# A change to a kernel

A Trainium2 kernel in raw Bass. Each change is traced through the code before it is run; then its result is given, and at the end why.

## The inputs

From the reference program:

~~~python
kernel_name = 'mk_perceiver_d1_seqx_r8_3b9205'
~~~

The reference program's inputs, by name, type and shape:

~~~text
x: float32 [32, 64, 512]
ctx_4096: float32 [32, 128, 512]
L0_xattn_Wq_d: float32 [512, 64]
L0_xattn_W_qk: float32 [64, 512]
L0_xattn_Wkv_d: float32 [512, 32]
L0_xattn_Wv_u: float32 [32, 512]
L0_attn_Wqkv: float32 [512, 384]
L0_attn_bqkv: float32 [384]
L0_attn_Wo: float32 [128, 512]
L0_attn_bo: float32 [512]
L0_ffn_weight: float32 [512, 512]
L0_ffn_hadamard: float32 [512, 512]
~~~

## The kernel

This version passes the check below. Parts that the changes do not touch are left out, as marked.

~~~python
from contextlib import ExitStack
import numpy as np
import concourse.bass as bass
from concourse import mybir
F32 = mybir.dt.float32
BF16 = mybir.dt.bfloat16
ALU = mybir.AluOpType
ACT = mybir.ActivationFunctionType
AX = mybir.AxisListType
P = 128
B, SQ, SKV, E = 32, 64, 128, 512
PAIRS = B // 2
EC = E // P
NH, LAT = 16, 32
LQ = E // 8
D2 = E // 4
EPS = 1e-5
ROUND = 1.5 * 2.0 ** 23
QMAX, QMIN, FLOOR = 7.0, -8.0, 1e-5
LOOP = (2, 6)
def perceiver_kernel(nc, x_rows, x_cols, ctx_cols, wq_d, w_qk, wkv_d, wv_u, wqkv, bqkv, wo, bo, weight, hadamard, out):
    with ExitStack() as ctx:
        def sb(name, shape, dt=F32):
            return ctx.enter_context(nc.sbuf_tensor(name, shape, dt))
        def sem(name):
            return ctx.enter_context(nc.semaphore(name))
        wq_raw = sb("wq_raw", [P, EC, LQ])
        wq_c = sb("wq_c", [P, EC, LQ])
        wkv_s = sb("wkv_s", [P, EC, LAT])
# ... lines 30 to 44 left out
        w_scale = sb("w_scale", [P, EC])
        w_half = sb("w_half", [P, EC])
        w_nhalf = sb("w_nhalf", [P, EC])
        w_wide = sb("w_wide", [P, EC, P])
# ... lines 49 to 55 left out
        xt = sb("xt", [P, 2, EC, P])
        ct = sb("ct", [P, 2, EC, 2 * SKV])
# ... lines 58 to 62 left out
        lat = sb("lat", [P, P + 2 * SKV])
# ... lines 64 to 106 left out
        prod = sb("prod", [P, E])
        res = sb("res", [P, 2, E])
        ps = ctx.enter_context(nc.psum_tensor("ps", [P, 8, 512], F32))
        B1, B2, B3, B4 = 4, 5, 6, 7
        def alone(i):
            return isinstance(i, int) and i <= 0
        def query_bank(i):
            return B2 if isinstance(i, int) and i == 0 else 0
        qit_bank = ps[:, B4, :].bitcast(BF16)[:, 0:E]
        ld_w = {k: sem("ld_" + k) for k in ("wq", "wkv", "wqk", "wv", "wqkv", "b", "wo", "w", "had")}
        ld_xt = [sem(f"ld_xt{i}") for i in range(2)]
        ld_ct = [sem(f"ld_ct{i}") for i in range(2)]
        ld_xr = [sem(f"ld_xr{i}") for i in range(2)]
        res_free = [sem(f"res_free{i}") for i in range(2)]
        last_stored = sem("last_stored")
        (consts_set, ident_set, zero_wv, mean_made, wq_ready, wabs_done, wscale_done, whalf_done, neg_done,
         tern_done, ternt_made, ternt_read, fold_made, wide_done, row_made, row_read, cb_made, const_ready, bvw_done,
         hmean_made, hmean_read, had_ready, half_int, half_prod, half_res) = [sem(n) for n in (
            "consts_set", "ident_set", "zero_wv", "mean_made", "wq_ready", "wabs_done", "wscale_done", "whalf_done",
            "neg_done", "tern_done", "ternt_made", "ternt_read", "fold_made", "wide_done", "row_made", "row_read",
            "cb_made", "const_ready", "bvw_done", "hmean_made", "hmean_read", "had_ready", "half_int", "half_prod",
            "half_res")]
        made = {k: sem("made_" + k) for k in (
            "lat", "qt", "ckv", "ckvk", "s", "pt", "u", "xo", "x2t", "qk", "v", "s2", "p2t", "o2t", "wo", "x3t", "had", "qit", "int")}
        read = {k: sem("read_" + k) for k in (
            "lat", "qt", "ckv", "ckvk", "pt", "u", "xo", "x2t", "qk", "v", "p2t", "o2t", "wo", "x3t", "had", "qit", "int")}
# ... lines 133 to 136 left out
        def after(eng, s, pair, per=1):
            if isinstance(pair, int) and pair < 0:
                return
            eng.wait_ge(s, (pair + 1) * per)
        def pipeline(body):
            def at(i):
                body(i, i // 2, i % 2, 0 <= i + 1 < PAIRS, 0 <= i < PAIRS, 0 <= i - 1 < PAIRS, 0 <= i - 2 < PAIRS)
            for i in range(-1, 2 * LOOP[0]):
                at(i)
            return at
        def looped(eng, body):
            at = pipeline(body)
            with eng.Fori(*LOOP) as j:
                body(j * 2, j, 0, True, True, True, True)
                body(j * 2 + 1, j, 1, True, True, True, True)
            for i in range(2 * LOOP[1], PAIRS + 2):
                at(i)
# ... lines 154 to 156 left out
            def load_queries(pair, par):
                sp.dma_start(xt[:, par], x_cols[bass.ds(pair, 1)].rearrange("o p c t -> (o p) c t")).then_inc(ld_xt[par], 16)
            def load_context(pair, par):
                sp.dma_start(ct[:, par], ctx_cols[bass.ds(pair, 1)].rearrange("o p c t -> (o p) c t")).then_inc(ld_ct[par], 16)
            def load_rows(pair, par):
                after(sp, read["xo"], pair - 2)
                sp.dma_start(xr[:, par], x_rows[bass.ds(pair, 1)].rearrange("o p e -> (o p) e")).then_inc(ld_xr[par], 16)
            def store(pair, par):
                after(sp, done["res"], pair)
                sp.dma_start(out[bass.ds(pair, 1)].rearrange("o p e -> (o p) e"), res[:, par]).then_inc(res_free[par], 16)
# ... lines 167 to 214 left out
        def _(pool):
# ... lines 216 to 228 left out
            def hadamard_centred():
                pool.wait_ge(hmean_read, 1)
                pool.wait_ge(done["nmx"], 3)
                for c in range(EC):
                    nc.gpsimd.tensor_tensor(had_s[:, c], had_s[:, c], had_mean[:], ALU.subtract).then_inc(had_ready, 1)
            def body(i, k, par, front, cross, self_, quant):
                if isinstance(i, int) and i == 1:
                    hadamard_centred()
                if self_:
                    after(pool, done["aux2"], i - 1)
                    after(pool, done["x2n"], i - 2)
                    after(pool, made["x2t"], i - 2)
                    nc.gpsimd.tensor_tensor(rstd2[:], aux2[:, 0:1], power[:], ALU.pow).then_inc(done["rstd2"], 1)
                    pool.wait_ge(consts_set, 3)
                    after(pool, done["rstd2"], i - 1)
                    nc.gpsimd.tensor_scalar(x2n[:], x2[:], aux2[:, 1:2], rstd2[:], ALU.add, ALU.mult)\
                        .then_inc(done["x2n"], 1)
                if quant:
                    after(pool, done["aux3"], i - 2)
                    after(pool, done["step"], i - 3)
                    nc.gpsimd.tensor_tensor(rstd3[:], aux3[:], power[:], ALU.pow).then_inc(done["rstd3"], 1)
                    pool.wait_ge(consts_set, 3)
                    after(pool, done["rstd3"], i - 2)
                    nc.gpsimd.tensor_scalar(floor3[:], aux3[:], rstd3[:], FLOOR, ALU.mult, ALU.mult)\
                        .then_inc(done["floor3"], 1)
                if self_:
                    if isinstance(i, int) and i == 1:
                        pool.wait_ge(const_ready, 1)
                    after(pool, read["wo"], i - 2)
                    nc.gpsimd.tensor_tensor(x2b[:], x2[:], const_row[:], ALU.add).then_inc(done["x2b"], 1)
                if front:
                    after(pool, done["aux1"], i + 1)
                    nc.gpsimd.tensor_tensor(qk_scale[:], aux1[:], power[:], ALU.pow).then_inc(done["qk_scale"], 1)
                if quant and not (isinstance(i, int) and i == PAIRS + 1):
                    after(pool, read["int"], i - 2)
                    pool.wait_ge(res_free[par], k * 16)
                    nc.gpsimd.tensor_tensor(res[:, par], prod[:], x3[:, par], ALU.add).then_inc(done["res"], 1)
            looped(pool, body)
        @block.scalar
        def _(act):
            def copy(dst, src):
                return nc.scalar.activation(dst, src, ACT.Copy)
            def body(i, k, par, front, cross, self_, quant):
                def exps(h0, h1):
                    for h in range(h0, h1):
                        last = nc.scalar.activation(prob[:, h, :], ps[:, h // 4, (h % 4) * P:(h % 4) * P + P], ACT.Exp,
                                                    bias=nmx[:, h:h + 1], scale=qk_scale[:])
                    return last
                def q_copy(slot, bank):
                    copy(q_t[:, slot], ps[:, bank, :].rearrange("p (c b q) -> p b c q", c=EC, b=2)).then_inc(read["qt"], 1)
                def pt_copy(r):
                    after(act, made["pt"], i * 4 + r)
                    copy(prob_t[:, r, :, :], ps[:, r, :].rearrange("p (c t) -> p c t", c=EC)).then_inc(read["pt"], 1)
                def latents():
                    after(act, made["lat"], i + 1)
                    cols = slice(0 if alone(i) or par == 1 else P, P + 2 * SKV)
                    copy(lat[:, cols], ps[:, B2, cols]).then_inc(read["lat"], 1)
                def x2_turned():
                    after(act, made["x2t"], i - 1)
                    copy(x2t[:], ps[:, B2, :].rearrange("p (c t) -> p c t", c=EC)).then_inc(read["x2t"], 1)
                def ternary_copy(half, bank):
                    act.wait_ge(ternt_made, half + 1)
                    copy(tern_t[:, :, 2 * half * P:2 * (half + 1) * P],
                         ps[:, bank, :].bitcast(BF16).rearrange("p (c o) -> p c o", c=EC)).then_inc(ternt_read, 1)
                if isinstance(i, int) and i == 0:
                    latents()
                if cross:
                    after(act, done["nmx"], i * 2)
                    exps(0, 6)
                if quant:
                    after(act, made["x3t"], i - 2)
                    after(act, made["had"], i - 3)
                    for h in range(2):
                        copy(x3t[:, 2 * h:2 * h + 2], ps[:, B3, 2 * h * P:(2 * h + 2) * P].rearrange("p (c t) -> p c t", c=2))\
                            .then_inc(read["x3t"], 1)
                if cross:
                    exps(6, 8).then_inc(done["exp"], 1)
                if front and not (isinstance(i, int) and i == 0):
                    latents()
                if cross:
                    after(act, done["nmx"], i * 2 + 1)
                    exps(8, 11)
                if self_ and not (isinstance(i, int) and i == 1):
                    x2_turned()
                if cross:
                    exps(11, 16).then_inc(done["exp"], 1)
# ... lines 315 to 317 left out
                if isinstance(i, int) and i == 1:
                    x2_turned()
                    pt_copy(2)
                    pt_copy(3)
                    act.wait_ge(made["qt"], 3)
                    q_copy(0, 0)
                if self_:
                    after(act, made["qk"], i - 1)
                    if isinstance(i, int) and i == 1:
                        act.wait_ge(ld_w["b"], 64)
                    nc.scalar.activation(q2[:], ps[:, B1, 0:P], ACT.Identity, bias=b_qkv[:, 0:1])
                    nc.scalar.activation(k2[:], ps[:, B1, P:2 * P], ACT.Identity, bias=b_qkv[:, 1:2])\
                        .then_inc(read["qk"], 1)
                    after(act, made["v"], i - 1)
                    copy(v2[:], ps[:, B2, 0:P]).then_inc(read["v"], 1)
                if front and par == 1 and not alone(i) and not (isinstance(i, int) and i == 1):
                    act.wait_ge(made["qt"], k + 3)
                    q_copy(0, 0)
                if isinstance(i, int) and i == 2:
                    ternary_copy(1, 0)
                if cross and not (isinstance(i, int) and i == 1):
                    pt_copy(2)
                    pt_copy(3)
                if isinstance(i, int) and i == 0:
                    act.wait_ge(hmean_made, 1)
                    copy(had_mean[:], ps[:, B3, :]).then_inc(hmean_read, 1)
                if isinstance(i, int) and i == -1:
                    after(act, made["qt"], i + 1)
# ... lines 346 to 353 left out
                if front and not (isinstance(i, int) and i == 0):
                    after(act, made["ckv"], i + 1)
                    copy(ckv[:, 1 - par], ps[:, B1, 0:2 * SKV]).then_inc(read["ckv"], 1)
                if self_:
                    after(act, made["p2t"], i - 1)
                    copy(p2t[:], ps[:, B3, 0:P]).then_inc(read["p2t"], 1)
                if cross:
                    after(act, made["u"], i)
                    after(act, made["xo"], i - 1)
                    copy(u_t[:], ps[:, B2, :].rearrange("p (c t) -> p c t", c=EC)).then_inc(read["u"], 1)
                if isinstance(i, int) and i == 1:
                    ternary_copy(0, B4)
                if self_:
                    after(act, made["o2t"], i - 1)
                    after(act, made["wo"], i - 2)
                    copy(o2t[:], ps[:, B3, 0:P]).then_inc(read["o2t"], 1)
                if front:
                    after(act, made["ckvk"], i + 1)
                    copy(ckv_k[:], ps[:, B1, 0:2 * P].rearrange("p (b l) -> p b l", b=2)[:, :, 0:LAT])\
                        .then_inc(read["ckvk"], 1)
                if isinstance(i, int) and i == 1:
                    act.wait_ge(row_made, 1)
                    copy(scale_row[:], ps[:, B4, :]).then_inc(row_read, 1)
            looped(act, body)
        @block.vector
        def _(dve):
            V = nc.vector
            dve.wait_ge(mean_made, 1)
            dve.wait_ge(ld_w["wq"], 16)
            V.tensor_tensor(wq_c[:], wq_raw[:], ps[:, B4, 0:LQ].unsqueeze(1).to_broadcast([P, EC, LQ]),
                            ALU.subtract).then_inc(wq_ready, 1)
            dve.wait_ge(ident_set, 4)
            V.tensor_reduce(fold[:], ident[:].rearrange("p (r l) -> p l r", r=4), AX.X, ALU.add).then_inc(fold_made, 1)
            dve.wait_ge(fold_made, 1)
            V.tensor_copy(fold4[:], fold[:].unsqueeze(1).to_broadcast([P, 4, LAT])).then_inc(fold_made, 1)
            def weight_sizes():
                dve.wait_ge(ld_w["w"], 16)
                for c in range(EC):
                    V.tensor_reduce(w_abs[:, c:c + 1], w_rows[:, c, :], AX.X, ALU.add, apply_absolute_value=True)\
                        .then_inc(wabs_done, 1)
            def weight_scales():
                dve.wait_ge(wabs_done, EC)
                V.tensor_scalar(w_scale[:], w_abs[:], 1.0 / E, FLOOR, ALU.mult, ALU.max).then_inc(wscale_done, 1)
                dve.wait_ge(wscale_done, 1)
                V.tensor_scalar(w_half[:], w_scale[:], 0.5, None, ALU.mult)
                V.tensor_scalar(w_nhalf[:], w_scale[:], -0.5, None, ALU.mult).then_inc(whalf_done, 1)
            def output_bias():
                dve.wait_ge(cb_made, 1)
                V.tensor_tensor(const_row[:], ps[:, B4, :], bo_row[:], ALU.add).then_inc(const_ready, 1)
            def ternary(c):
                dve.wait_ge(whalf_done, 1)
                if c:
                    dve.wait_ge(tern_done, c)
                V.tensor_scalar(w_neg[:], w_rows[:, c, :], w_nhalf[:, c:c + 1], None, ALU.is_lt).then_inc(neg_done, 1)
                dve.wait_ge(neg_done, c + 1)
                V.scalar_tensor_tensor(tern[:, c, :], w_rows[:, c, :], w_half[:, c:c + 1], w_neg[:], ALU.is_gt,
                                       ALU.subtract).then_inc(tern_done, 1)
            def body(i, k, par, front, cross, self_, quant):
                first = isinstance(i, int)
                def largest(pair, half):
                    h = slice(8 * half, 8 * half + 8)
                    V.tensor_reduce(mx[:, h], ps[:, 2 * half:2 * half + 2, :].rearrange("p r (c k) -> p (r c) k", c=EC),
                                    AX.X, ALU.max).then_inc(done["mx"], 1)
                    after(dve, done["qk_scale"], pair)
                    dve.wait_ge(done["mx"], pair * 2 + 1 + half)
                    V.tensor_scalar(nmx[:, h], mx[:, h], qk_scale[:], -1.0, ALU.mult, ALU.mult).then_inc(done["nmx"], 1)
                def sums(half):
                    h = slice(8 * half, 8 * half + 8)
                    dve.wait_ge(done["exp"], i * 2 + 1 + half)
                    V.tensor_reduce(sum_a[:, h], prob[:, h, :], AX.X, ALU.add).then_inc(done["sum"], 1)
                def row_variance():
                    dve.wait_ge(ld_xr[1 - par], (k + par + 1) * 16)
                    after(dve, made["lat"], i + 1)
                    V.bn_stats(stat1[:], xr[:, 1 - par]).then_inc(done["stat1"], 1)
                    dve.wait_ge(ld_w["wq"], 16)
                    after(dve, done["stat1"], i + 1)
                    V.bn_aggr(mv1[:], stat1[:]).then_inc(done["mv1"], 1)
                def row_scale():
                    after(dve, done["mv1"], i + 1)
                    after(dve, done["qk_scale"], i)
                    V.tensor_scalar(aux1[:], mv1[:, 1:2], EPS, float(LAT), ALU.add, ALU.mult).then_inc(done["aux1"], 1)
                def second_query():
                    dve.wait_ge(made["qt"], k + 3)
                    V.tensor_copy(q_t[:, 1], ps[:, 1, :].rearrange("p (c b q) -> p b c q", c=EC, b=2)).then_inc(read["qt"], 1)
                def second_max():
                    after(dve, made["s2"], i - 1)
                    V.tensor_reduce(mx2[:], ps[:, B3, 0:SQ], AX.X, ALU.max).then_inc(done["mx2"], 1)
                    after(dve, done["mx2"], i - 1)
                    V.tensor_scalar(nmx2[:], mx2[:], -float(D2) ** -0.5, None, ALU.mult).then_inc(done["nmx2"], 1)
                if self_:
# ... lines 444 to 451 left out
                    V.tensor_tensor(x2[:], xm[:].rearrange("p h d -> p (h d)"), xr[:, 1 - par], ALU.add)\
                        .then_inc(read["xo"], 1)
                    after(dve, read["xo"], i - 1)
                    V.bn_stats(stat2[:], x2[:]).then_inc(done["stat2"], 1)
                    dve.wait_ge(ld_w["wq"], 16)
                    after(dve, done["stat2"], i - 1)
                    V.bn_aggr(mv2[:], stat2[:]).then_inc(done["mv2"], 1)
                    after(dve, done["mv2"], i - 1)
                    V.tensor_scalar(aux2[:, 1:2], mv2[:, 0:1], -1.0, None, ALU.mult)
                    V.tensor_scalar(aux2[:, 0:1], mv2[:, 1:2], EPS, None, ALU.add).then_inc(done["aux2"], 1)
                if cross and not (first and i == 1):
                    largest(i, 1)
                if first and i == 0:
                    dve.wait_ge(made["qt"], 2)
                    V.tensor_copy(q_t[:, 1], ps[:, B2, :].rearrange("p (c b q) -> p b c q", c=EC, b=2)).then_inc(read["qt"], 1)
                    dve.wait_ge(made["ckv"], 2)
                    V.tensor_copy(ckv[:, 1], ps[:, B1, 0:2 * SKV]).then_inc(read["ckv"], 1)
                    sums(0)
                    dve.wait_ge(made["pt"], 1)
                    V.tensor_copy(prob_t[:, 0, :, :], ps[:, 0, :].rearrange("p (c t) -> p c t", c=EC)).then_inc(read["pt"], 1)
                    dve.wait_ge(ld_w["b"], 64)
                    V.tensor_copy(bv_wide[:], b_qkv[:, 2:3].to_broadcast([P, P])).then_inc(bvw_done, 1)
                    row_variance()
                    dve.wait_ge(done["exp"], 2)
                    row_scale()
                    sums(1)
                    weight_sizes()
                    weight_scales()
                    dve.wait_ge(made["s"], 2)
                    largest(1, 0)
                    largest(1, 1)
                if first and i == 1:
                    output_bias()
                    dve.wait_ge(done["rsum"], 1)
                    sums(0)
                    ternary(0)
                    sums(1)
                    second_query()
                    ternary(1)
                    row_variance()
                    row_scale()
                    second_max()
                    ternary(2)
                    V.tensor_copy(w_wide[:], w_scale[:].unsqueeze(2).to_broadcast([P, EC, P])).then_inc(wide_done, 1)
                if quant:
                    after(dve, read["wo"], i - 2)
                    V.bn_stats(stat3[:], x3[:, par]).then_inc(done["stat3"], 1)
                    dve.wait_ge(ld_w["wq"], 16)
                    after(dve, done["stat3"], i - 2)
                    V.bn_aggr(mv3[:], stat3[:]).then_inc(done["mv3"], 1)
                    after(dve, done["mv3"], i - 2)
                    after(dve, done["floor3"], i - 3)
                    V.tensor_scalar(aux3[:], mv3[:, 1:2], EPS, None, ALU.add).then_inc(done["aux3"], 1)
                    after(dve, made["had"], i - 2)
                    V.tensor_reduce(amax[:], ps[:, B4, :], AX.X, ALU.max, apply_absolute_value=True)\
                        .then_inc(done["amax"], 1)
                    if first and i == 2:
                        ternary(3)
                    after(dve, done["amax"], i - 2)
                    after(dve, done["floor3"], i - 2)
                    after(dve, done["qscale"], i - 3)
                    V.tensor_scalar(step_raw[:], amax[:], floor3[:], 1.0 / QMAX, ALU.max, ALU.mult)\
                        .then_inc(done["step"], 1)
                    after(dve, done["step"], i - 2)
                    V.reciprocal(qinv[:], step_raw[:]).then_inc(done["qinv"], 1)
                    after(dve, done["qinv"], i - 2)
                    V.tensor_scalar(z[:], ps[:, B4, :], qinv[:], ROUND, ALU.mult, ALU.add).then_inc(read["had"], 1)
                    after(dve, read["had"], i - 2)
                    V.tensor_scalar(qi[:], z[:], ROUND, QMAX, ALU.subtract, ALU.min).then_inc(done["qi"], 1)
# ... lines 521 to 546 left out
                if quant:
                    after(dve, read["int"], i - 3)
                    V.tensor_scalar(qscale[:], step_raw[:], rstd3[:], None, ALU.mult).then_inc(done["qscale"], 1)
                if front and not (first and i == 0):
                    after(dve, made["s"], i + 1)
                    largest(i + 1, 0)
                if quant:
                    if not (isinstance(i, int) and i == PAIRS + 1):
                        after(dve, made["int"], i - 2)
                    after(dve, done["qscale"], i - 2)
                    after(dve, done["res"], i - 3)
                    if isinstance(i, int) and i == 2:
                        dve.wait_ge(row_read, 1)
# ... lines 560 to 579 left out
            looped(dve, body)
        @block.tensor
        def _(pe):
            def keep_busy(count, bank):
                for _ in range(count):
                    pe.matmul(ps[:, bank, 0:P], mean_w[:], mean_w[:], start=True, stop=True)
            pe.wait_ge(consts_set, 3)
            keep_busy(4, 0)
            pe.wait_ge(ld_w["wq"], 16)
            for c in range(EC):
                mm = pe.matmul(ps[:, B4, 0:LQ], mean_w[:], wq_raw[:, c, :], start=(c == 0), stop=(c == EC - 1))
            mm.then_inc(mean_made, 1)
            keep_busy(1, 0)
            pe.wait_ge(ident_set, 4)
            pe.wait_ge(wq_ready, 1)
            def wide_bias():
                pe.wait_ge(bvw_done, 1)
                pe.wait_ge(ld_w["wo"], 16)
                pe.matmul(ps[:, B4, :], bv_wide[:], wo_s[:], start=True, stop=True).then_inc(cb_made, 1)
            def wide_scale():
                pe.wait_ge(wide_done, 1)
                pe.wait_ge(ternt_read, 1)
                for o in range(EC):
                    mm = pe.transpose(ps[:, B4, o * P:(o + 1) * P], w_wide[:, o, :], ident[:])
                mm.then_inc(row_made, 1)
            def hadamard_mean(c0, c1):
                pe.wait_ge(ld_w["had"], 16)
                for c in range(c0, c1):
                    mm = pe.matmul(ps[:, B3, :], mean_w[:], had_s[:, c, :], start=(c == 0), stop=(c == EC - 1))
                if c1 == EC:
                    mm.then_inc(hmean_made, 1)
            def ternary_transposed(half, bank):
                pe.wait_ge(tern_done, 2 * (half + 1))
                pe.wait_ge(const_ready, 1)
                for c in range(EC):
                    for o in range(2):
                        col = (2 * c + o) * P
                        mm = pe.transpose(ps[:, bank, :].bitcast(BF16)[:, col:col + P],
                                          tern[:, 2 * half + o, c * P:(c + 1) * P], ident_b[:])
                mm.then_inc(ternt_made, 1)
            def body(i, k, par, front, cross, self_, quant):
                first = isinstance(i, int)
                def transposed(r):
                    if r % 2 == 0:
                        pe.wait_ge(done["exp"], i * 2 + r // 2 + 1)
                    for c in range(EC):
                        mm = pe.transpose(ps[:, r, c * P:(c + 1) * P], prob[:, 4 * r + c, :], ident[:])
                    mm.then_inc(made["pt"], 1)
                if self_:
                    after(pe, read["u"], i - 1)
# ... lines 630 to 633 left out
                    for c in range(EC):
                        mm = pe.matmul(ps[:, B1, c * P:(c + 1) * P], u_t[:, c, :], wv_bd[:, c, :], start=True, stop=True)
                    mm.then_inc(made["xo"], 1)
                if quant:
                    if first and i == PAIRS + 1:
# ... lines 639 to 642 left out
                    mm.then_inc(made["x3t"], 1)
                if front and alone(i):
                    pe.wait_ge(ld_xt[1 - par], 16)
                    for h in range(2):
                        for t in range(2):
                            c = 2 * t + h
                            pe.matmul(ps[64 * t:64 * t + 64, B2, 0:P], wq_c[:, c, :], xt[:, 1 - par, c, :],
                                      start=(h == 0), stop=(h == 1))
                elif front and par == 1:
                    for t in range(2):
                        pe.wait_ge(ld_xt[t], (k + 2) * 16)
                    for c in range(EC):
                        for t in range(2):
                            pe.matmul(ps[64 * t:64 * t + 64, B2, 0:P], wq_c[:, c, :], xt[:, t, c, :],
                                      start=(c == 0), stop=(c == EC - 1))
                if front:
                    if first and i == 2:
                        pe.wait_ge(ternt_read, 1)
                    pe.wait_ge(ld_ct[1 - par], (k + par + 1) * 16)
                    if first and i == -1:
                        pe.wait_ge(ld_w["wkv"], 16)
                    for c in range(EC):
                        mm = pe.matmul(ps[32 * c:32 * c + 32, B2, P:P + 2 * SKV], wkv_s[:, c, :], ct[:, 1 - par, c, :],
                                       start=True, stop=True)
                    mm.then_inc(made["lat"], 1)
                if quant:
                    if first and i >= PAIRS:
                        keep_busy(2, 0)
                    after(pe, read["int"], i - 3)
                    if first and i == 2:
                        pe.wait_ge(row_read, 1)
                        pe.wait_ge(had_ready, EC)
                    for c in range(EC):
                        if c % 2 == 0:
                            pe.wait_ge(read["x3t"], (i - 2) * 2 + 1 + c // 2)
                        mm = pe.matmul(ps[:, B4, :], x3t[:, c, :], had_s[:, c, :], start=(c == 0), stop=(c == EC - 1))
                    mm.then_inc(made["had"], 1)
                def projected():
                    if first and i == -1:
                        pe.wait_ge(ld_w["wqk"], 32)
                        pe.wait_ge(fold_made, 2)
                    if alone(i):
                        for c in range(EC):
                            mm = pe.matmul(ps[:, query_bank(i), c * P:(c + 1) * P], wqk2[:, c * P:(c + 1) * P], lat[:, 0:P],
                                           start=True, stop=True)
                        mm.then_inc(made["qt"], 1)
                    pe.matmul(ps[:, B1, 0:2 * SKV], fold4[:].rearrange("p r l -> p (r l)"), lat[:, P:P + 2 * SKV],
                              start=True, stop=True).then_inc(made["ckv"], 1)
                def x2_turned():
                    after(pe, done["x2n"], i - 1)
                    if front:
                        after(pe, read["lat"], i + 1)
                    for c in range(EC):
                        mm = pe.transpose(ps[:, B2, c * P:(c + 1) * P], x2n[:, c * P:(c + 1) * P], ident[:])
                    mm.then_inc(made["x2t"], 1)
                def paired_projection():
                    pe.wait_ge(read["pt"], i * 4 + 2)
                    for c in range(EC):
                        for t in range(2):
                            g = slice(64 * t, 64 * t + 64)
                            mm = pe.matmul(ps[:, t, c * P:(c + 1) * P], wqk2[g, c * P:(c + 1) * P], lat[g, 0:P],
                                           start=True, stop=True)
                    mm.then_inc(made["qt"], 1)
                if self_ and not (first and i == 1):
                    x2_turned()
                if cross:
                    if first and i == 0:
                        keep_busy(4, B4)
                        after(pe, read["lat"], i + 1)
                        projected()
                        hadamard_mean(0, 2)
                    transposed(0)
                    transposed(1)
                if first and i == 0:
                    hadamard_mean(2, EC)
                if first and i == 1:
                    transposed(2)
                    transposed(3)
                    x2_turned()
                    paired_projection()
                if self_:
# ... lines 724 to 733 left out
                    for c in range(EC):
                        mm = pe.matmul(ps[:, B2, 0:P], x2t[:, c, :], wqkv_s[:, c, 2 * P:3 * P],
                                       start=(c == 0), stop=(c == EC - 1))
                    mm.then_inc(made["v"], 1)
                if front and par == 1 and not alone(i) and not (first and i == 1):
                    paired_projection()
                if first and i == 2:
                    pe.wait_ge(read["pt"], i * 4 + 1)
                    ternary_transposed(1, 0)
                if cross and not (first and i == 1):
                    transposed(2)
                    transposed(3)
                if first and i == 0:
                    wide_bias()
                if self_:
                    if first and i == PAIRS:
                        keep_busy(2, 0)
                    after(pe, read["qk"], i - 1)
                    if first and i == 1:
                        pe.wait_ge(hmean_read, 1)
# ... lines 754 to 761 left out
                        keep_busy(10, 0)
                    after(pe, done["qi"], i - 2)
                    for c in range(EC):
                        mm = pe.transpose(qit_bank[:, c * P:(c + 1) * P], qi[:, c * P:(c + 1) * P], ident_b[:])
                    mm.then_inc(made["qit"], 1)
                if front and not (first and i == 0):
                    if first and i == -1:
                        keep_busy(1, 0)
                    after(pe, read["lat"], i + 1)
                    projected()
                    if first and i == -1:
                        keep_busy(2, B3)
                def weighted_sum():
                    pe.wait_ge(read["pt"], i * 4 + 4)
                    after(pe, read["ckvk"], i)
                    if first and i == 0:
                        pe.wait_ge(read["qt"], 2)
                    if self_:
                        after(pe, read["v"], i - 1)
                    for bb in range(2):
                        for r in range(4):
                            mm = pe.matmul(ps[32 * r:32 * r + 32, B2, :].rearrange("p (c t) -> p c t", c=EC)
                                           [:, :, 64 * bb:64 * bb + 64],
                                           ckv_k[:, bb, :],
                                           prob_t[:, r, :, 64 * bb:64 * bb + 64], start=True, stop=True)
                    mm.then_inc(made["u"], 1)
                def scores():
                    if alone(i):
                        after(pe, read["qt"], i + 1)
                    elif par == 1:
                        pe.wait_ge(read["qt"], 2 * k + 4)
                    if first and i == 2:
                        pe.wait_ge(ternt_read, 2)
                    after(pe, read["ckv"], i + 1)
                    if cross:
                        pe.wait_ge(read["pt"], i * 4 + 4)
                    for c in range(EC):
                        for r in range(4):
                            g = slice(32 * r, 32 * r + 32)
                            for bb in range(2):
                                mm = pe.matmul(ps[64 * bb:64 * bb + 64, r, c * P:(c + 1) * P], q_t[g, 1 - par, bb, c, :],
                                               ckv[g, 1 - par, bb * SKV:(bb + 1) * SKV], start=True, stop=True)
                    mm.then_inc(made["s"], 1)
                if first and i == 0:
                    scores()
                if cross:
                    weighted_sum()
                if first and i == 1:
                    ternary_transposed(0, B4)
                if self_:
                    after(pe, done["exp2"], i - 1, 2)
                    pe.transpose(ps[:, B3, 0:P], p2[:], ident[:]).then_inc(made["p2t"], 1)
                if front and not (first and i == 0):
                    scores()
                if self_:
                    after(pe, read["p2t"], i - 1)
                    after(pe, read["v"], i - 1)
                    pe.matmul(ps[:, B3, 0:P], v2[:], p2t[:], start=True, stop=True).then_inc(made["o2t"], 1)
                if front:
                    for bb in range(2):
                        mm = pe.transpose(ps[:, B1, bb * P:(bb + 1) * P], ckv[:, 1 - par, bb * SKV:(bb + 1) * SKV], ident[:])
                    mm.then_inc(made["ckvk"], 1)
                if quant:
                    if first and i == PAIRS + 1:
# ... lines 826 to 845 left out
def kernel(x, ctx_4096, L0_xattn_Wq_d, L0_xattn_W_qk, L0_xattn_Wkv_d, L0_xattn_Wv_u, L0_attn_Wqkv, L0_attn_bqkv,
# ... lines 847 to 860 left out
    for name, a in named:
        a = np.ascontiguousarray(a)
        arrays[name] = a
        args.append(nc.dram_tensor(name, a.shape, mybir.dt.from_np(a.dtype), kind="ExternalInput").ap())
    args.append(nc.dram_tensor("y", (PAIRS, P, E), F32, kind="ExternalOutput").ap())
# ... lines 866 to 869 left out
~~~

## The check

Each version is built for the chip and then run in the instruction-level simulator with its race detector on. The run must end, and the outputs must be finite and agree with the reference within bounds. A version can fail by a data race, a semaphore race, a deadlock, NaN or inf, wrong values, a read of memory that it has not written, or a refusal by the build. The simulator fills memory that was never written with NaN and refuses most reads of bytes that still belong to an earlier tile. The race detector takes semaphore waits and drains, with what follows from them, as order. Queue order serves between TensorE's matmuls and transposes, except in the row-tile case below; on another engine it does not order a compute instruction's write after an earlier compute instruction's read, whatever the distance. It also counts as data races, when nothing orders them, two engines on one PSUM bank and 32-partition quadrant, reads included; two matmuls from different row tiles of one tiling mode into one bank and quadrant; and two Pool instructions in which different Q7 cores both read or both write the same 16 partitions, the cores being counted from each operand's start partition. A wait on an engine's compute instruction covers its earlier compute instructions. Most reads of SBUF or PSUM bytes last written under another tensor's name are refused, padding included.

## Change 1, to the kernel above

~~~diff
--- before.py
+++ after.py
@@ -110,6 +110,8 @@
         B1, B2, B3, B4 = 4, 5, 6, 7
         def alone(i):
             return isinstance(i, int) and i <= 0
+        def context_bank(i):
+            return B3 if isinstance(i, int) and i == -1 else B2
         def query_bank(i):
             return B2 if isinstance(i, int) and i == 0 else 0
         qit_bank = ps[:, B4, :].bitcast(BF16)[:, 0:E]
@@ -119,6 +121,7 @@
         ld_xr = [sem(f"ld_xr{i}") for i in range(2)]
         res_free = [sem(f"res_free{i}") for i in range(2)]
         last_stored = sem("last_stored")
+        xt0_made, xt0_read = sem("xt0_made"), sem("xt0_read")
         (consts_set, ident_set, zero_wv, mean_made, wq_ready, wabs_done, wscale_done, whalf_done, neg_done,
          tern_done, ternt_made, ternt_read, fold_made, wide_done, row_made, row_read, cb_made, const_ready, bvw_done,
          hmean_made, hmean_read, had_ready, half_int, half_prod, half_res) = [sem(n) for n in (
@@ -256,6 +259,9 @@
                         pool.wait_ge(const_ready, 1)
                     after(pool, read["wo"], i - 2)
                     nc.gpsimd.tensor_tensor(x2b[:], x2[:], const_row[:], ALU.add).then_inc(done["x2b"], 1)
+                if isinstance(i, int) and i == 1:
+                    pool.wait_ge(wscale_done, 1)
+                    nc.gpsimd.tensor_copy(w_wide[:], w_scale[:].unsqueeze(2).to_broadcast([P, EC, P])).then_inc(wide_done, 1)
                 if front:
                     after(pool, done["aux1"], i + 1)
                     nc.gpsimd.tensor_tensor(qk_scale[:], aux1[:], power[:], ALU.pow).then_inc(done["qk_scale"], 1)
@@ -280,9 +286,12 @@
                     after(act, made["pt"], i * 4 + r)
                     copy(prob_t[:, r, :, :], ps[:, r, :].rearrange("p (c t) -> p c t", c=EC)).then_inc(read["pt"], 1)
                 def latents():
+                    if isinstance(i, int) and i == -1:
+                        act.wait_ge(xt0_made, 1)
+                        copy(lat[:, 0:P], ps[:, B2, 0:P]).then_inc(xt0_read, 1)
                     after(act, made["lat"], i + 1)
-                    cols = slice(0 if alone(i) or par == 1 else P, P + 2 * SKV)
-                    copy(lat[:, cols], ps[:, B2, cols]).then_inc(read["lat"], 1)
+                    cols = slice(0 if par == 1 and not alone(i) else P, P + 2 * SKV)
+                    copy(lat[:, cols], ps[:, context_bank(i), cols]).then_inc(read["lat"], 1)
                 def x2_turned():
                     after(act, made["x2t"], i - 1)
                     copy(x2t[:], ps[:, B2, :].rearrange("p (c t) -> p c t", c=EC)).then_inc(read["x2t"], 1)
@@ -290,8 +299,6 @@
                     act.wait_ge(ternt_made, half + 1)
                     copy(tern_t[:, :, 2 * half * P:2 * (half + 1) * P],
                          ps[:, bank, :].bitcast(BF16).rearrange("p (c o) -> p c o", c=EC)).then_inc(ternt_read, 1)
-                if isinstance(i, int) and i == 0:
-                    latents()
                 if cross:
                     after(act, done["nmx"], i * 2)
                     exps(0, 6)
@@ -305,6 +312,9 @@
                     exps(6, 8).then_inc(done["exp"], 1)
                 if front and not (isinstance(i, int) and i == 0):
                     latents()
+                if isinstance(i, int) and i == 2:
+                    ternary_copy(0, B1)
+                    ternary_copy(1, B2)
                 if cross:
                     after(act, done["nmx"], i * 2 + 1)
                     exps(8, 11)
@@ -333,8 +343,6 @@
                 if front and par == 1 and not alone(i) and not (isinstance(i, int) and i == 1):
                     act.wait_ge(made["qt"], k + 3)
                     q_copy(0, 0)
-                if isinstance(i, int) and i == 2:
-                    ternary_copy(1, 0)
                 if cross and not (isinstance(i, int) and i == 1):
                     pt_copy(2)
                     pt_copy(3)
@@ -361,8 +369,6 @@
                     after(act, made["u"], i)
                     after(act, made["xo"], i - 1)
                     copy(u_t[:], ps[:, B2, :].rearrange("p (c t) -> p c t", c=EC)).then_inc(read["u"], 1)
-                if isinstance(i, int) and i == 1:
-                    ternary_copy(0, B4)
                 if self_:
                     after(act, made["o2t"], i - 1)
                     after(act, made["wo"], i - 2)
@@ -386,9 +392,9 @@
             V.tensor_reduce(fold[:], ident[:].rearrange("p (r l) -> p l r", r=4), AX.X, ALU.add).then_inc(fold_made, 1)
             dve.wait_ge(fold_made, 1)
             V.tensor_copy(fold4[:], fold[:].unsqueeze(1).to_broadcast([P, 4, LAT])).then_inc(fold_made, 1)
-            def weight_sizes():
+            def weight_sizes(c0, c1):
                 dve.wait_ge(ld_w["w"], 16)
-                for c in range(EC):
+                for c in range(c0, c1):
                     V.tensor_reduce(w_abs[:, c:c + 1], w_rows[:, c, :], AX.X, ALU.add, apply_absolute_value=True)\
                         .then_inc(wabs_done, 1)
             def weight_scales():
@@ -459,6 +465,9 @@
                     after(dve, done["mv2"], i - 1)
                     V.tensor_scalar(aux2[:, 1:2], mv2[:, 0:1], -1.0, None, ALU.mult)
                     V.tensor_scalar(aux2[:, 0:1], mv2[:, 1:2], EPS, None, ALU.add).then_inc(done["aux2"], 1)
+                if first and i == 0:
+                    dve.wait_ge(made["lat"], 2)
+                    V.tensor_copy(lat[:], ps[:, B2, 0:P + 2 * SKV]).then_inc(read["lat"], 1)
                 if cross and not (first and i == 1):
                     largest(i, 1)
                 if first and i == 0:
@@ -475,24 +484,24 @@
                     dve.wait_ge(done["exp"], 2)
                     row_scale()
                     sums(1)
-                    weight_sizes()
-                    weight_scales()
+                    weight_sizes(0, 3)
                     dve.wait_ge(made["s"], 2)
                     largest(1, 0)
+                    weight_sizes(3, EC)
                     largest(1, 1)
                 if first and i == 1:
                     output_bias()
+                    weight_scales()
                     dve.wait_ge(done["rsum"], 1)
                     sums(0)
                     ternary(0)
                     sums(1)
                     second_query()
-                    ternary(1)
                     row_variance()
                     row_scale()
                     second_max()
+                    ternary(1)
                     ternary(2)
-                    V.tensor_copy(w_wide[:], w_scale[:].unsqueeze(2).to_broadcast([P, EC, P])).then_inc(wide_done, 1)
                 if quant:
                     after(dve, read["wo"], i - 2)
                     V.bn_stats(stat3[:], x3[:, par]).then_inc(done["stat3"], 1)
@@ -505,8 +514,6 @@
                     after(dve, made["had"], i - 2)
                     V.tensor_reduce(amax[:], ps[:, B4, :], AX.X, ALU.max, apply_absolute_value=True)\
                         .then_inc(done["amax"], 1)
-                    if first and i == 2:
-                        ternary(3)
                     after(dve, done["amax"], i - 2)
                     after(dve, done["floor3"], i - 2)
                     after(dve, done["qscale"], i - 3)
@@ -550,6 +557,8 @@
                 if front and not (first and i == 0):
                     after(dve, made["s"], i + 1)
                     largest(i + 1, 0)
+                if first and i == 1:
+                    ternary(3)
                 if quant:
                     if not (isinstance(i, int) and i == PAIRS + 1):
                         after(dve, made["int"], i - 2)
@@ -583,8 +592,9 @@
             def keep_busy(count, bank):
                 for _ in range(count):
                     pe.matmul(ps[:, bank, 0:P], mean_w[:], mean_w[:], start=True, stop=True)
+            pe.wait_ge(consts_set, 1)
+            keep_busy(6, 0)
             pe.wait_ge(consts_set, 3)
-            keep_busy(4, 0)
             pe.wait_ge(ld_w["wq"], 16)
             for c in range(EC):
                 mm = pe.matmul(ps[:, B4, 0:LQ], mean_w[:], wq_raw[:, c, :], start=(c == 0), stop=(c == EC - 1))
@@ -598,7 +608,7 @@
                 pe.matmul(ps[:, B4, :], bv_wide[:], wo_s[:], start=True, stop=True).then_inc(cb_made, 1)
             def wide_scale():
                 pe.wait_ge(wide_done, 1)
-                pe.wait_ge(ternt_read, 1)
+                pe.wait_ge(const_ready, 1)
                 for o in range(EC):
                     mm = pe.transpose(ps[:, B4, o * P:(o + 1) * P], w_wide[:, o, :], ident[:])
                 mm.then_inc(row_made, 1)
@@ -610,7 +620,6 @@
                     mm.then_inc(hmean_made, 1)
             def ternary_transposed(half, bank):
                 pe.wait_ge(tern_done, 2 * (half + 1))
-                pe.wait_ge(const_ready, 1)
                 for c in range(EC):
                     for o in range(2):
                         col = (2 * c + o) * P
@@ -646,8 +655,11 @@
                     for h in range(2):
                         for t in range(2):
                             c = 2 * t + h
-                            pe.matmul(ps[64 * t:64 * t + 64, B2, 0:P], wq_c[:, c, :], xt[:, 1 - par, c, :],
-                                      start=(h == 0), stop=(h == 1))
+                            mm = pe.matmul(ps[64 * t:64 * t + 64, B2, 0:P], wq_c[:, c, :], xt[:, 1 - par, c, :],
+                                           start=(h == 0), stop=(h == 1))
+                    if i == -1:
+                        mm.then_inc(xt0_made, 1)
+                        keep_busy(1, 0)
                 elif front and par == 1:
                     for t in range(2):
                         pe.wait_ge(ld_xt[t], (k + 2) * 16)
@@ -656,15 +668,15 @@
                             pe.matmul(ps[64 * t:64 * t + 64, B2, 0:P], wq_c[:, c, :], xt[:, t, c, :],
                                       start=(c == 0), stop=(c == EC - 1))
                 if front:
-                    if first and i == 2:
-                        pe.wait_ge(ternt_read, 1)
                     pe.wait_ge(ld_ct[1 - par], (k + par + 1) * 16)
                     if first and i == -1:
                         pe.wait_ge(ld_w["wkv"], 16)
                     for c in range(EC):
-                        mm = pe.matmul(ps[32 * c:32 * c + 32, B2, P:P + 2 * SKV], wkv_s[:, c, :], ct[:, 1 - par, c, :],
+                        mm = pe.matmul(ps[32 * c:32 * c + 32, context_bank(i), P:P + 2 * SKV], wkv_s[:, c, :], ct[:, 1 - par, c, :],
                                        start=True, stop=True)
                     mm.then_inc(made["lat"], 1)
+                if first and i == 1:
+                    wide_bias()
                 if quant:
                     if first and i >= PAIRS:
                         keep_busy(2, 0)
@@ -676,20 +688,33 @@
                         if c % 2 == 0:
                             pe.wait_ge(read["x3t"], (i - 2) * 2 + 1 + c // 2)
                         mm = pe.matmul(ps[:, B4, :], x3t[:, c, :], had_s[:, c, :], start=(c == 0), stop=(c == EC - 1))
+                        if first and i == 2 and c == 0:
+                            pe.wait_ge(read["xo"], 2)
+                            ternary_transposed(0, B1)
+                        if first and i == 2 and c == 2:
+                            pe.wait_ge(read["lat"], 4)
+                            ternary_transposed(1, B2)
                     mm.then_inc(made["had"], 1)
                 def projected():
                     if first and i == -1:
                         pe.wait_ge(ld_w["wqk"], 32)
                         pe.wait_ge(fold_made, 2)
+                        pe.wait_ge(xt0_read, 1)
+                    else:
+                        after(pe, read["lat"], i + 1)
                     if alone(i):
                         for c in range(EC):
                             mm = pe.matmul(ps[:, query_bank(i), c * P:(c + 1) * P], wqk2[:, c * P:(c + 1) * P], lat[:, 0:P],
                                            start=True, stop=True)
                         mm.then_inc(made["qt"], 1)
+                    if first and i == -1:
+                        after(pe, read["lat"], 0)
                     pe.matmul(ps[:, B1, 0:2 * SKV], fold4[:].rearrange("p r l -> p (r l)"), lat[:, P:P + 2 * SKV],
                               start=True, stop=True).then_inc(made["ckv"], 1)
                 def x2_turned():
                     after(pe, done["x2n"], i - 1)
+                    if first and i == 2:
+                        pe.wait_ge(ternt_read, 2)
                     if front:
                         after(pe, read["lat"], i + 1)
                     for c in range(EC):
@@ -707,14 +732,13 @@
                     x2_turned()
                 if cross:
                     if first and i == 0:
-                        keep_busy(4, B4)
-                        after(pe, read["lat"], i + 1)
+                        keep_busy(2, B4)
                         projected()
-                        hadamard_mean(0, 2)
+                        hadamard_mean(0, 1)
                     transposed(0)
                     transposed(1)
                 if first and i == 0:
-                    hadamard_mean(2, EC)
+                    hadamard_mean(1, 3)
                 if first and i == 1:
                     transposed(2)
                     transposed(3)
@@ -737,14 +761,11 @@
                     mm.then_inc(made["v"], 1)
                 if front and par == 1 and not alone(i) and not (first and i == 1):
                     paired_projection()
-                if first and i == 2:
-                    pe.wait_ge(read["pt"], i * 4 + 1)
-                    ternary_transposed(1, 0)
                 if cross and not (first and i == 1):
                     transposed(2)
                     transposed(3)
                 if first and i == 0:
-                    wide_bias()
+                    hadamard_mean(3, EC)
                 if self_:
                     if first and i == PAIRS:
                         keep_busy(2, 0)
@@ -765,9 +786,6 @@
                         mm = pe.transpose(qit_bank[:, c * P:(c + 1) * P], qi[:, c * P:(c + 1) * P], ident_b[:])
                     mm.then_inc(made["qit"], 1)
                 if front and not (first and i == 0):
-                    if first and i == -1:
-                        keep_busy(1, 0)
-                    after(pe, read["lat"], i + 1)
                     projected()
                     if first and i == -1:
                         keep_busy(2, B3)
@@ -790,8 +808,6 @@
                         after(pe, read["qt"], i + 1)
                     elif par == 1:
                         pe.wait_ge(read["qt"], 2 * k + 4)
-                    if first and i == 2:
-                        pe.wait_ge(ternt_read, 2)
                     after(pe, read["ckv"], i + 1)
                     if cross:
                         pe.wait_ge(read["pt"], i * 4 + 4)
@@ -806,8 +822,6 @@
                     scores()
                 if cross:
                     weighted_sum()
-                if first and i == 1:
-                    ternary_transposed(0, B4)
                 if self_:
                     after(pe, done["exp2"], i - 1, 2)
                     pe.transpose(ps[:, B3, 0:P], p2[:], ident[:]).then_inc(made["p2t"], 1)
~~~

### Trace

1. Hunks in order.
 - `context_bank`: bank B3 for i=-1, else B2. New semaphores `xt0_made`, `xt0_read`.
 - Pool, i=1: new `w_wide` copy after `wscale_done`.
 - ACT `latents`: at i=-1, `lat[:, 0:P]` comes from B2 and the rest from B3. The i=0 call is removed.
 - ACT: both `ternary_copy` calls now stand together at i=2, from B1 and B2.
 - DVE: `lat` copy at i=0; weight sizes split; `weight_scales` at i=1; `ternary(1)` later, `ternary(3)` at the end of i=1; `w_wide` copy removed.
 - PE start: six dummy matmuls after `consts_set` 1.
 - PE `wide_scale`: waits `const_ready`. `ternary_transposed` loses that wait.
 - PE: xt0 signal; context bank; `wide_bias` at i=1; ternary transposes inside the i=2 `had` loop; waits in `projected` and `x2_turned`; Hadamard mean split 1/2/1. The `ternt_read` waits before the i=2 context and scores go.

2. Trip i=-1 (par 1). PE writes `ps[..., B2, 0:P]`, increments `xt0_made` to 1, runs one dummy in bank 0, then writes columns 128:384 of B3 and sets `made["lat"]`=1. ACT waits `xt0_made` 1, copies B2 to `lat[:, 0:128]`, then waits `made["lat"]` 1 and copies B3. Since `alone(-1)` holds, `cols` is 128:384, so the two copies cover all 384 columns. Does the query projection read `lat` early? `pe.wait_ge(xt0_read, 1)` precedes its read of `lat[:, 0:P]`, and `after(pe, read["lat"], 0)` means >=1 before the ckv matmul reads `lat[:, P:]`. ACT may write columns 128:384 while PE reads 0:128, which are disjoint bytes. PE in B3 or bank 0 while ACT reads B2 touches other banks. `keep_busy(2, B3)` follows the >=1 wait, so ACT has left B3.

3. Trip i=0 (par 0). PE rewrites B2 after having passed `xt0_read` 1, and sets `made["lat"]`=2. DVE waits for 2, copies all 384 columns and raises `read["lat"]` to 2. Are the old `lat` readers finished? They are PE matmuls issued before the one that incremented to 2, and a wait on an engine's compute instruction covers its earlier compute instructions. ACT's earlier writes to `lat` reach DVE through PE's passed waits. `projected()` takes the else branch, waits >=2, and only then writes qt into B2. The semaphore has two incrementers: ACT makes 1, DVE makes 2, ACT makes 3. Each later one follows a `made["lat"]` that PE raised after waiting for the earlier count (in `projected`), so no wait is met by the wrong increment.

4. Does the DVE copy stall i=0? It stands before `largest(0,1)`. PE reaches `made["lat"]`=2 with only load waits, and the DVE copy has no other wait. ACT's `exps` need nmx from pair 0, and PE's `transposed(0)` follows `projected`. No cycle arises there.

5. Hadamard mean: c=0 starts B3, c=1..2 follow `transposed(1)`, c=3 follows `transposed(3)` and sets `hmean_made`. The printed i=0 work between them uses other banks, so the accumulation bits of B3 survive. ACT waits `hmean_made` after its `pt_copy(3)`, matching the PE order. Pool's in-place subtraction still follows `hmean_read`.

6. `wide_bias` at i=1 writes B4 after `bvw_done`, raised by DVE in i=0. DVE's `output_bias` waits `cb_made`, reads B4, and raises `const_ready`. PE issues `wide_bias` before anything at i=1 that depends on const_row. `weight_scales` then finds `wabs_done`=4 (3+1 at i=0).

7. Pool at i=1: x2b waits `const_ready`, then the copy waits `wscale_done` 1. Both come from DVE before its wait on `done["rsum"]`. The copy reads and writes SBUF only, which Pool may do. Afterwards Pool computes qk_scale from `aux1`, and DVE's `row_scale` needs only the previous qk_scale count. `w_wide` now has one writer, and `wide_scale` waits `wide_done`. That function's call is in left-out lines; its B4 predecessor on the printed path is `wide_bias`, whose reader is closed by `const_ready`. ACT's `row_read` is still awaited at i=2 before B4 is reused.

8. Ternary at i=2. `ternary(3)` runs at the end of DVE's i=1, after `made["s"]` 3, which PE's `scores` at i=1 raises; PE no longer waits for tern at i=1. So `tern_done` reaches 4 before DVE enters i=2. `w_neg` reuse remains guarded by `tern_done` c.

9. B1 at i=2: is it free? The last writer is the xo group of pair 1. PE waits `read["xo"]` 2, raised by DVE after the x2 addition. The lines that read B1 into `xm` are left out, but they precede that increment on DVE. The transposes give `ternt_made` 1. B2: `read["lat"]` >=4 is the i=2 latents (1, 2, 3 for i=-1, 0, 1). `ternt_made` becomes 2. `had` accumulates in B4 with transposes only in B1 and B2, so the bits in B4 are untouched.

10. Cycle at i=2? ACT's order is exps(0,6), two x3t copies, exps(6,8), latents, ternary copies. Its nmx count 5 comes from DVE at the end of i=1. PE's order is x3t, lat, had c=0 (`read["x3t"]` 1), transposes 0, c=1, c=2 (count 2), transposes 1. ACT's x3t copies precede its latents, and latents precede the ternary copies. DVE gets xo before PE's wait, and reaches its wait on `made["had"]` after `largest(2,1)`. All waits look backwards.

11. Who reuses B1 and B2 next? `x2_turned` at i=2 waits `ternt_read` 2 before writing B2, and the q/k projection into B1 comes later on PE. This wait also replaces the removed ones ahead of any `tern_t` matmul. Bank 0 no longer carries ternary data, so dropping the scores wait loses nothing.

12. Is `mean_w` written at `consts_set` 1? PE formerly waited for 3 before reading it. The Pool lines that set the constants are left out, so whether its memset is the first increment is not visible. If it were not, the dummies would read unwritten or racing bytes. Nothing printed contradicts the first place; the later wait for 3 still guards the real matmul.

13. Weighing: no printed fault remains. The riskiest new access is the bf16 transposes into B1 and B2 during i=2, closed by `pe.wait_ge(ternt_read, 2)` with the `read["xo"]` and `read["lat"]` waits. The unseen order of the constants is the residual risk. A pass is forecast.

Verdict before the run: it passes the check (chance of passing: 83 in 100).

### Result

The version failed with a data race.

~~~text
PsumBankConflict: PSUM bank conflict (core 0): PE WRITE(ps) and the earlier Activation READ(ps) both use PSUM bank 4, partitions 0-31, and nothing orders them: the earlier instruction is Activation instruction #5 and engine PE is only synchronized with Activation instructions through #4.
Prior Instruction I-449 : ACT Activation wait:S[made_ckvk]>=1 out=[dt.float32@ckv_k_set:[[64, 128], [1, 64]]] in=[dt.float32@ps_set+2048:[[4096, 128], [128, 2], [1, 32]], 0, 1, 0] func=ActivationFunctionType.Copy  update:S[read_ckvk]++1
Current Instruction I-2060 :  PE Matmult out=[dt.float32@ps_set+2048:[[4096, 128], [1, 256]]] in=[dt.float32@lat_set+128:[[384, 128], [1, 256]], dt.float32@fold4_set:[[128, 128], [1, 128]]] start_tensor_calc=True stop_tensor_calc=True tile_size=(128, 128) tile_position=(0, 0)  update:S[made_ckv]++1
~~~

## Why change 1 failed

Another version passed the same check. Against the failing version:

~~~diff
--- before.py
+++ after.py
@@ -702,6 +702,8 @@
                         pe.wait_ge(xt0_read, 1)
                     else:
                         after(pe, read["lat"], i + 1)
+                        if first and i == 0:
+                            pe.wait_ge(read["ckvk"], 1)
                     if alone(i):
                         for c in range(EC):
                             mm = pe.matmul(ps[:, query_bank(i), c * P:(c + 1) * P], wqk2[:, c * P:(c + 1) * P], lat[:, 0:P],
~~~

At i=-1 PE transposes into B1 (bank 4) and ACT drains it with `copy(ckv_k[:], ps[:, B1, 0:2 * P]...)`, raising `read["ckvk"]`: Activation instruction #5. At i=0 `projected()` writes `ps[:, B1, 0:2 * SKV]`, the reported matmul I-2060.

Before the change, PE waited there for `read["lat"]` >= 2. ACT's `latents()` at i=0 raised it, later in ACT's program than the ckvk copy. By the check's rule that a wait on an engine's compute instruction covers its earlier compute instructions, that also released B1. The change deletes that ACT call and lets DVE raise the count to 2. `after(pe, read["lat"], i + 1)` now says nothing about ACT #5, so PE is ordered only through #4. PE's own wait, `after(pe, read["ckvk"], i)` in `weighted_sum`, comes after the write.

The repair's `pe.wait_ge(read["ckvk"], 1)` waits on that very read and cures the fault. A chip is exposed too: the Trainium skill's PSUM page says a TensorE write and a ScalarE read overlapping in one bank and quadrant raise `PSUM_COLLISION` and can return wrong data. The two also touch the same columns. Whether they would overlap in time was not run.

The trace in hindsight. Step 3 went wrong. It said `projected()` "takes the else branch, waits >=2, and only then writes qt into B2" and stopped there; the same function's next matmul, ckv into B1, was never traced. Step 1 recorded "The i=0 call is removed" without listing what else that ACT increment had released.

The printed code was enough. At i=-1 the `front` branch of ACT ends with the ckvk copy out of B1. At i=0 `latents()` used to follow it, and `looped` unrolls both trips in order. Asking which ACT reads of B1 the new DVE count of 2 covers shows that the ckvk copy is not among them.

Step 9 asked whether B1 was free only for i=2, and step 13 named that as the riskiest place. The semaphore counts in steps 2 and 3 recount correctly. The unseen constants of step 12 were not what the check reported.

To carry over. When a semaphore increment moves to another engine, list every earlier access of the old engine that the wait had covered, and find for each bank reused after that wait which remaining wait still covers it.
